# A change to a kernel

A Trainium2 kernel in Tile. Each change is traced through the code before it is run; then its result is given, and at the end why.

## The inputs

From the reference program:

~~~python
kernel_name = 'mk_conv_seq_d4_conv_nchw128_8b2629'
~~~

The reference program's inputs, by name, type and shape:

~~~text
x: float32 [4, 128, 64, 64]
L0_conv_Wq: float32 [128, 128]
L0_conv_bq: float32 [128]
L0_conv_Wk: float32 [128, 128]
L0_conv_bk: float32 [128]
L0_conv_Wv: float32 [128, 128]
L0_conv_bv: float32 [128]
L0_conv_gamma: float32 [1]
L1_conv_w_shift1: float32 [128, 128, 3, 3]
L1_conv_w_add1: float32 [128, 128, 3, 3]
L1_conv_bn1_gamma: float32 [128]
L1_conv_bn1_beta: float32 [128]
L1_conv_w_shift2: float32 [128, 128, 3, 3]
L1_conv_w_add2: float32 [128, 128, 3, 3]
L1_conv_bn2_gamma: float32 [128]
L1_conv_bn2_beta: float32 [128]
L2_conv_ln1_w: float32 [128]
L2_conv_ln2_w: float32 [128]
L2_conv_dw_w: float32 [64, 1, 3, 3]
L2_conv_dw_b: float32 [64]
L2_conv_qkvl_w: float32 [128, 64, 1, 1]
L2_conv_qkvl_b: float32 [128]
L2_conv_fc1_w: float32 [512, 128, 1, 1]
L2_conv_fc1_b: float32 [512]
L2_conv_pos_w: float32 [512, 1, 3, 3]
L2_conv_pos_b: float32 [512]
L2_conv_fc2_w: float32 [128, 512, 1, 1]
L2_conv_fc2_b: float32 [128]
L3_conv_illumination: float32 [2, 1, 32, 32]
L3_conv_gradient: float32 [2, 1, 32, 32]
L3_conv_illum_w: float32 [1, 129, 1, 1]
L3_conv_illum_b: float32 [1]
L3_conv_rms_w: float32 [128]
L3_conv_in_proj_w: float32 [512, 128]
L3_conv_conv_w: float32 [256, 1, 4]
L3_conv_conv_b: float32 [256]
L3_conv_x_proj_w: float32 [40, 256]
L3_conv_dt_proj_w: float32 [256, 8]
L3_conv_dt_proj_b: float32 [256]
L3_conv_A_log: float32 [256, 16]
L3_conv_A_b_log: float32 [256, 16]
L3_conv_D_param: float32 [256]
L3_conv_out_proj_w: float32 [128, 256]
L3_conv_ln_w: float32 [128]
L3_conv_ln_b: float32 [128]
L3_conv_alpha: float32 []
L3_conv_gamma: float32 []
~~~

## The kernel

This version passes the check below. Parts that the changes do not touch are left out, as marked.

~~~python
import math
from contextlib import ExitStack
from itertools import chain, islice
import concourse.bass as bass
import concourse.tile as tile
from concourse import mybir
from concourse._compat import with_exitstack
from concourse.masks import make_identity
F32 = mybir.dt.float32
BF16 = mybir.dt.bfloat16
U32 = mybir.dt.uint32
I32 = mybir.dt.int32
AF = mybir.ActivationFunctionType
ALU = mybir.AluOpType
AX = mybir.AxisListType
PSUM = bass.MemoryType.PSUM
DRAM = bass.MemoryType.DRAM
P = 128
# ... lines 19 to 24 left out
NB = N // BK
RB = BK // W
TAPS = 9
# ... lines 28 to 37 left out
    def __init__(self, nc, pool):
        self.pool = pool
        self.ident = pool.tile([P, P], F32, name="ident")
        make_identity(nc, self.ident)
        self.ones = pool.tile([P, P], F32, name="ones")
        nc.vector.memset(self.ones, 1.0)
        self.mean = pool.tile([P, P], F32, name="mean")
        nc.vector.memset(self.mean, 1.0 / P)
        self.eps = pool.tile([P, 1], F32, name="eps")
        nc.vector.memset(self.eps, 1e-5)
        self.one_col = pool.tile([P, 1], F32, name="one_col")
        nc.vector.memset(self.one_col, 1.0)
# ... lines 50 to 53 left out
        nc.scalar.activation(out, out, AF.Exp, scale=-0.5)
# ... lines 55 to 143 left out
                unit[u, "sum"] = sb.tile([P, BK], F32, tag="ssum", name=f"ssum{u}")
                nc.gpsimd.tensor_tensor(unit[u, "sum"], ets[u, 0], at, ALU.add)
            elif j > 1:
                nc.gpsimd.tensor_tensor(unit[u, "sum"], unit[u, "sum"], at, ALU.add)
# ... lines 148 to 155 left out
            nc.tensor.matmul(psm, cm.ones, unit[u, "sum"], start=True, stop=True)
# ... lines 157 to 169 left out
        for _ in keys_and_values(0):
# ... lines 171 to 173 left out
        units = B * NB
# ... lines 175 to 221 left out
        wqs = qp.tile([P, TAPS * P], F32, name=f"{tag}wqf")
# ... lines 223 to 225 left out
def thirds(tc, pool, x, name, bufs=2):
    nc, then = tc.nc, tc.keep_in_program_order
    parts = [pool.tile(x.shape, BF16, tag=f"third{i}", bufs=bufs, name=f"{name}_{i}") for i in range(3)]
    for i in range(2):
        then(nc.scalar.copy(parts[i], x))
        then(nc.vector.tensor_tensor(x if i == 0 else parts[2], x, parts[i], ALU.subtract))
    return parts
def shifted(tc, out, powers, parts, t):
    y, x = divmod(t, 3)
    for i, part in enumerate(parts):
        tc.keep_in_program_order(tc.nc.tensor.matmul(
            out, powers[:, t, :], part[:, y : y + RB, x : x + W],
            start=(t + i == 0), stop=(t == TAPS - 1 and i == 2),
        ))
# ... lines 240 to 242 left out
GROUPS = BK // P
TC = TAPS * P // 3
class Sparse:
    def __init__(self, tc, cm, ctx, w_add, tag, thirds=True):
        self.tc, self.cm, self.tag = tc, cm, tag
        self.raw = tc.keep_in_program_order
        nc = tc.nc
        cp = ctx.enter_context(tc.tile_pool(name=f"{tag}k", bufs=1))
# ... lines 251 to 263 left out
        nc.vector.tensor_reduce(self.high, self.wa, AX.X, ALU.max, negate=True)
        self.low = cp.tile([P, 1], F32, name=f"{tag}low")
        nc.vector.tensor_reduce(self.low, self.wa, AX.X, ALU.min, negate=True)
# ... lines 267 to 278 left out
        self.before = cp.tile([P, P], F32, name=f"{tag}before")
        nc.vector.tensor_scalar(self.before, self.place, self.lane, 1.0, ALU.subtract, ALU.is_gt)
        self.crowded = cp.tile([P, B * N // P], F32, name=f"{tag}crowded")
# ... lines 282 to 289 left out
        for h in range(0, P, W):
            for x in range(3):
                to, of = max(1 - x, 0), max(x - 1, 0)
# ... lines 293 to 327 left out
    def pools(self, ctx, r_bufs):
        def pool(name, bufs, **kw):
            return ctx.enter_context(self.tc.tile_pool(name=f"{self.tag}{name}", bufs=bufs, **kw))
        self.tp = pool("t", 1)
        self.kp = pool("q", 2)
# ... lines 333 to 337 left out
        self.ps_o = pool("po", 2, space=PSUM)
        self.ps_c = pool("pc", 1, space=PSUM)
# ... lines 340 to 342 left out
    def ranks(self, q, v):
        nc, then, u = self.tc.nc, self.tc.keep_in_program_order, f"{self.tag}{q}"
        shape = [P, BK]
# ... lines 346 to 359 left out
        nc, then, u = self.tc.nc, self.tc.keep_in_program_order, f"{self.tag}{q}"
# ... lines 361 to 367 left out
    def listed(self, q, v, near, counts):
        nc, then, u = self.tc.nc, self.tc.keep_in_program_order, f"{self.tag}{q}"
        small, data = [P, GROUPS], [P, GROUPS, TOP]
        def new(shape, name, dtype=F32):
# ... lines 372 to 378 left out
        count = new(small, "count")
        then(nc.vector.tensor_reduce(count, away.rearrange("p (j k) -> p j k", k=P), AX.X, ALU.add))
        then(nc.vector.tensor_scalar(count, count, 1.0 / FAR, float(P), ALU.mult, ALU.add))
        full = new(small, "full")
# ... lines 383 to 385 left out
        pb = self.ps_c.tile([P, 2, GROUPS], F32, tag="cv", name=f"pbase{u}")
        then(nc.tensor.matmul(pb[:, 0, :], self.before, full, start=True, stop=False, skip_group_check=True))
        then(nc.tensor.matmul(pb[:, 1, :], self.cm.ones, full, start=False, stop=True, skip_group_check=True))
        at, where = new(data, "at8"), new(data, "where", U32)
# ... lines 390 to 394 left out
        crowded = self.crowded[:, GROUPS * q : GROUPS * (q + 1)]
        then(nc.vector.tensor_scalar(crowded, pb[:, 1, :], float(P), None, ALU.is_gt))
        base = new(small, "base")
# ... lines 398 to 419 left out
        pl = self.ps_c.tile([P, GROUPS, FIELDS], F32, tag="cv", name=f"plist{u}")
# ... lines 421 to 427 left out
        for _ in range(AFTER):
            yield
        value, of = self.kp.tile(small, F32, tag="value", name=f"value{u}"), new([P, GROUPS, 2], "of")
# ... lines 431 to 446 left out
    def slots(self, q, v, key, ranks, size, tag, bufs):
        nc, then, u = self.tc.nc, self.tc.keep_in_program_order, f"{self.tag}{q}"
        n, nw = len(ranks), BK // size
        hot = self.kp.tile([P, n, BK], F32, tag=f"hot{tag}", bufs=bufs, name=f"hot{tag}{u}")
        at = self.kp.tile([P, n, nw], F32, tag=f"at{tag}", bufs=bufs, name=f"at{tag}{u}")
        step = 2
        for l0 in range(0, n, step):
            m = min(step, n - l0)
            hp = self.kp.tile([P, step, BK], F32, tag="hp", bufs=1, name=f"hp{tag}{u}_{l0}")
# ... lines 456 to 466 left out
    def totals(self, q, v, below):
        nc, then, u = self.tc.nc, self.tc.keep_in_program_order, f"{self.tag}{q}"
        sp = self.tp.tile([P, BK], F32, tag="t0", name=f"sp{u}")
        then(nc.vector.scalar_tensor_tensor(sp, below, 1.0, v, ALU.subtract, ALU.mult))
        yield
        pt = self.ps_c.tile([P, GROUPS], F32, tag="cv", name=f"ptot{u}")
        for j in range(GROUPS):
            then(nc.tensor.matmul(
                pt[:, j : j + 1], sp[:, bass.ts(j, P)], self.cm.one_col, start=(j == 0), stop=(j == GROUPS - 1),
                skip_group_check=True,
            ))
        for _ in range(AFTER):
            yield
        total = self.kp.tile([P, GROUPS], F32, tag="total", name=f"total{u}")
        then(nc.vector.tensor_copy(total, pt))
        yield total
    def distance(self, on_act, at, name, weights=None):
        nc, then = self.tc.nc, self.raw
# ... lines 485 to 514 left out
        nc, then = self.tc.nc, self.tc.keep_in_program_order
        ts = self.op.tile([P, TAPS * P], F32, tag="ts", name=f"ts{self.tag}{name}")
# ... lines 517 to 526 left out
    def combine(self, b, n, ts):
        for t in range(TAPS):
# ... lines 529 to 531 left out
            for row, m in spans:
# ... lines 533 to 537 left out
                of = (row - r) * W
# ... lines 539 to 544 left out
def sparse_adder(tc, cm, sp, x_d, wqs, stats, counts, p_d, y_d, tag):
    nc = tc.nc
    then = tc.keep_in_program_order
    with ExitStack() as ctx:
# ... lines 549 to 552 left out
        def fetch(q):
            if q >= blocks:
                return None
            b, k = divmod(q, NB)
            t = xin_pool.tile([P, RB + 2, HP], F32, tag="xin", name=f"{tag}xin{q}")
            then(nc.gpsimd.memset(t[:, :, 0:HP:HP - 1], 0.0))
            if k == 0:
                then(nc.gpsimd.memset(t[:, 0, 1 : 1 + W], 0.0))
            if k == NB - 1:
                then(nc.gpsimd.memset(t[:, RB + 1, 1 : 1 + W], 0.0))
            lo, hi = max(RB * k - 1, 0), min(RB * (k + 1) + 1, H)
            at = lo - (RB * k - 1)
            nc.sync.dma_start(t[:, at : at + hi - lo, 1 : 1 + W], rows(x_d[b])[:, lo:hi, :])
            return t
        near_ranks = [float(l + 1) for l in range(S_NEAR)]
        xins, parts, ready = {q: fetch(q) for q in range(2)}, {}, {}
# ... lines 569 to 572 left out
        def convolved(q):
            xins[q + 2] = fetch(q + 2)
            here = parts.pop(q)
            b, k = divmod(q, NB)
            pc = sp.ps_c.tile([P, BK], F32, tag="cv", name=f"{tag}pc{q}")
            for t in range(TAPS):
                shifted(tc, pc, wqs, here, t)
                yield
            split(q + 1)
            yield
            for _ in range(AFTER):
                yield
            v = pp.tile([P, BK], F32, tag="p", name=f"{tag}p{q}")
            then(nc.vector.tensor_scalar(v, pc, -1.0, None, ALU.mult))
            nc.sync.dma_start(p_d[b, :, bass.ts(k, BK)], v)
            yield v
        def found(q):
# ... lines 590 to 595 left out
            got = []
# ... lines 597 to 605 left out
        def finished(b, k):
            kind = 0 if k == 0 else 2 if k == NB - 1 else 1
# ... lines 608 to 613 left out
        for _ in found(0):
            pass
        groups = blocks * GROUPS
# ... lines 617 to 623 left out
        steps, due = iter(()), 0.0
        for m in range(groups):
            q, j = divmod(m, GROUPS)
            if j == 0:
                for _ in steps:
                    pass
                below, total, hot_n, at_n, value, lanes, hot_l = ready.pop(q)
                steps = found(q + 1) if q + 1 < blocks else iter(())
            def beside(of):
                nonlocal due
                for waits in list(ripe):
                    waits[0] -= 1
                    if waits[0] == 0:
                        finished(*waits[1:])
                        ripe.remove(waits)
                due += of * 88.0 / per
                while due >= 1.0:
                    due -= 1.0
                    next(steps, None)
# ... lines 643 to 645 left out
            for l in range(S_NEAR):
# ... lines 647 to 652 left out
                if l == 1 and waiting is not None:
# ... lines 654 to 657 left out
            waiting = (m, t, total[:, j : j + 1])
        combined(*waiting)
        for _, b, k in ripe:
            finished(b, k)
def sparse_rest(tc, cm, sp, left, stats, p_d, y_d, tag):
    nc = tc.nc
    F = 4
    with ExitStack() as ctx:
        bp = ctx.enter_context(tc.tile_pool(name=f"{tag}b", bufs=1))
        base = bp.tile([P, F], F32, name=f"{tag}base")
        for l in range(F):
            nc.vector.memset(base[:, l : l + 1], float(1 + l))
        with tc.For_i(0, left, F):
            with ExitStack() as inner_ctx:
# ... lines 672 to 674 left out
                for q in range(B * NB):
# ... lines 676 to 680 left out
                    of = sp.crowded[:, GROUPS * q : GROUPS * (q + 1)].unsqueeze(2).broadcast_to([P, GROUPS, P])
                    far4 = far.rearrange("p (j k) -> p j k", k=P)
                    nc.vector.tensor_tensor(far4, far4, of, ALU.mult)
                    *_, (hot, at) = sp.slots(f"r{q}", v, far, ranks, P, "f", 1)
                    for j in range(GROUPS):
                        m = GROUPS * q + j
                        t = sp.open_rows(f"r{m}")
                        for l in range(F):
                            r = sp.distance(l % 2 == 1, at[:, l, j : j + 1], f"r{m}_{l}")
                            sp.add_far(t, hot[:, l, bass.ts(j, P)], r, l == 0, l == F - 1)
                        n = m % (N // P)
                        sp.combine(b, n, sp.closed(t, f"r{m}", None))
                        for kk in sp.done(n):
                            y = sp.op.tile([P, BK], F32, tag="ev", name=f"{tag}y{b}_{kk}")
                            nc.sync.dma_start(y, y_d[b, :, bass.ts(kk, BK)])
                            nc.vector.tensor_tensor(y, y, sp.bank(b, kk), ALU.subtract)
                            nc.vector.bn_stats(stats[:, NB * b + kk, :], y)
                            nc.sync.dma_start(y_d[b, :, bass.ts(kk, BK)], y)
                nc.vector.tensor_scalar(base, base, float(F), None, ALU.add)
SPAN = N + P
PLAN = (
# ... lines 702 to 704 left out
    (10, ((25, 4), (24, 4), (21, 4), (18, 4), (14, 4), (10, 3), (2, 2), (2, 3), (0, 2), (0, 2))),
)
HELD = tuple(dense + len(packed) for dense, packed in PLAN)
MOST = max(HELD)
# ... lines 709 to 714 stand in the diff
    def __init__(self, rings):
        self.rings = rings
        self.start()
    def start(self):
        self.at = [0.0, 0.0]
        self.tensor = 0.0
        self.free = ([], [])
        self.made = []
# ... lines 723 to 738 left out
    def next(self):
        ends = []
        for e in range(2):
            ring, free = self.rings[e], self.free[e]
            nth = len(free) + sum(f == e for f in self.made) - ring
            late = free[nth] if nth >= 0 else 0.0
            ends.append(max(self.at[e], late) + self.MAKE[e])
        e = 1 if ends[1] < ends[0] else 0
        self.at[e] = ends[e]
        return e
    def used(self, e):
        self.made.append(e)
        self.tensor = max(self.tensor, self.at[e]) + self.USE
        if len(self.made) > 2:
            self.free[self.made.pop(0)].append(self.tensor)
class Paced:
    def __init__(self, tc, pace):
        self.of, self.pace = tc, pace
    def __getattr__(self, name):
        return getattr(self.of, name)
# ... lines 759 to 764 stand in the diff
        self.pace = Pace(RINGS)
        self.tc = Paced(tc, self.pace)
        nc = tc.nc
        self.rows_d, self.taps_d, self.every_d = rows_d, taps_d, every_d
        cp = ctx.enter_context(tc.tile_pool(name=f"{tag}z", bufs=1))
        self.ones = cp.tile([P, P], BF16, name=f"{tag}ones")
        nc.vector.memset(self.ones, 1.0)
# ... lines 772 to 780 left out
        nc.vector.tensor_scalar(self.level, self.lane, -1.0, float(P), ALU.mult, ALU.add)
        self.minus = cp.tile([P, 1], F32, name=f"{tag}minus")
        nc.vector.memset(self.minus, -1.0)
# ... lines 784 to 787 left out
        nc.gpsimd.iota(
            self.seat, [[1, 32 + P]], base=-32, channel_multiplier=0, allow_small_or_imprecise_dtypes=True
        )
        self.spot = cp.tile([P, 32], F32, name=f"{tag}spot")
        nc.gpsimd.iota(
            self.spot, [[1, 32]], base=0, channel_multiplier=0, allow_small_or_imprecise_dtypes=True
# ... lines 794 to 799 left out
        with tc.tile_pool(name=f"{tag}f", bufs=1) as fp:
# ... lines 801 to 804 left out
            for of in rows_d:
                nc.sync.dma_start(
                    of.rearrange("(r p) c -> p r c", p=P), far.unsqueeze(1).broadcast_to([P, SPAN // P, P])
                )
                nc.sync.dma_start(of[0:1, :], none)
    def pools(self, ctx):
        def pool(name, bufs, **kw):
            return ctx.enter_context(self.tc.tile_pool(name=f"{self.tag}{name}", bufs=bufs, **kw))
        self.bp = pool("b", 4)
        self.qp = pool("q", 1)
        self.xp = pool("x", 2)
# ... lines 816 to 822 stand in the diff
        self.ps_t = pool("pt", 5, space=PSUM)
        self.ps_o = pool("po", 2, space=PSUM)
        self.ps_c = pool("pc", 1, space=PSUM)
# ... lines 826 to 833 stand in the diff
        groups = N // P
        def fetch(k):
            t = self.xp.tile([P, RB + 2, HP], F32, tag="xin", name=f"xin{u}_{k}")
            then(nc.gpsimd.memset(t[:, :, 0:HP:HP - 1], 0.0))
            if k == 0:
                then(nc.gpsimd.memset(t[:, 0, 1 : 1 + W], 0.0))
            if k == NB - 1:
                then(nc.gpsimd.memset(t[:, RB + 1, 1 : 1 + W], 0.0))
            lo, hi = max(RB * k - 1, 0), min(RB * (k + 1) + 1, H)
            at = lo - (RB * k - 1)
# ... lines 844 to 850 stand in the diff
        classes, state = [], {"rank": None}
        def flagged(i, pc):
            v = self.ap.tile([P, BK], F32, tag="v", name=f"v{u}_{i}")
            then(nc.scalar.activation(v, pc, AF.Identity, scale=-1.0))
            flags = []
            for name, at, op in (("some", 0.0, ALU.not_equal), ("within", self.low, ALU.is_lt), ("over", self.high, ALU.is_le)):
                f = self.ap.tile([P, BK], BF16, tag=name, name=f"{name}{u}_{i}")
                if flags:
                    then(nc.vector.scalar_tensor_tensor(f, v, at, flags[0], op, ALU.mult))
                else:
# ... lines 861 to 882 stand in the diff
                rank, self.line, cls, 0.0 if i == 0 else state["rank"][:, BK - 1 : BK], ALU.mult, ALU.add
            ))
            state["rank"] = rank
# ... lines 886 to 944 stand in the diff
        then(nc.vector.tensor_copy(base, pb[:, 0:1]))
        whole = self.lp.tile([P, 1], I32, tag="a_whole", name=f"whole{u}")
        then(nc.vector.tensor_copy(whole, base))
        then(nc.vector.tensor_scalar(whole, whole, 127, None, ALU.bitwise_and))
        low = self.lp.tile([P, 1], F32, tag="a_low", name=f"low{u}")
        then(nc.vector.tensor_copy(low, whole))
# ... lines 951 to 957 stand in the diff
            then(nc.tensor.matmul(
# ... lines 959 to 968 stand in the diff
        then(nc.vector.tensor_copy(self.number[s], to))
        then(nc.vector.tensor_scalar(self.inside_held[s], to, float(HELD[s] * P - 1), None, ALU.min))
        away = self.lp.tile([P, groups], F32, tag="a_away", name=f"away{u}")
        then(nc.vector.tensor_scalar(away, to, 0.5, 1e6, ALU.is_lt, ALU.mult))
        target = self.qp.tile([P, groups], I32, tag="target", name=f"target{u}")
        then(nc.vector.tensor_tensor(target, to, away, ALU.add))
        yield
        key = f"rows{u}"
        for g in range(groups):
            i, j = divmod(g, groups // 4)
            ins = nc.gpsimd.indirect_dma_start(
                self.rows_d[s], bass.IndirectOffsetOnAxis(ap=target[:, g : g + 1], axis=0), turned[i][:, j, :], None,
                bounds_check=SPAN - 1, oob_is_err=False,
            )
            self.tc.declare_no_dep(ins.ins, group=key, reason="rows of their own")
            self.tc.add_to_no_dep_group(key, ins.ins)
            if g % 4 == 3:
# ... lines 986 to 1029 stand in the diff
        then(nc.vector.tensor_scalar(below, v, self.low, None, ALU.is_ge))
        dead = new([P, P], "dead")
        then(nc.vector.scalar_tensor_tensor(dead, v, self.high, below, ALU.is_le, ALU.max))
        yield
        masked = new([P, P], "masked")
        then(nc.vector.scalar_tensor_tensor(masked, dead, -FAR, v, ALU.mult, ALU.add))
        sp = new([P, P], "sp")
        then(nc.vector.scalar_tensor_tensor(sp, below, 0.5, v, ALU.subtract, ALU.mult))
        yield
        count = new([P, WINS], "count")
        then(nc.vector.tensor_reduce(count, dead.rearrange("p (w j) -> p w j", j=32), AX.X, ALU.add))
        then(nc.vector.tensor_scalar(count, count, -1.0, float(32 - slots), ALU.mult, ALU.add))
        then(nc.vector.tensor_scalar(count, count, 0.0, None, ALU.max))
# ... lines 1043 to 1053 stand in the diff
        for r in range(rounds):
            where = self.lp.tile([P, WINS, 8], U32, tag="where", name=f"where{u}_{r}")
            for w in range(WINS):
                part = masked[:, bass.ts(w, 32)]
                then(nc.vector.max(at[:, r, w, :], part))
                then(nc.vector.max_index(where[:, w, :], at[:, r, w, :], part))
                if r < rounds - 1:
                    then(nc.vector.match_replace(part, at[:, r, w, :], part, -FAR))
                yield
            then(nc.vector.tensor_copy(of[:, r], where))
# ... lines 1064 to 1073 stand in the diff
                hot = self.hp.tile([P, 8, WINS, 32], F32, tag="hot", name=f"hot{u}_{r}")
                then(nc.vector.tensor_tensor(
                    hot[:, :m], self.spot.unsqueeze(1).unsqueeze(1).broadcast_to([P, m, WINS, 32]),
                    of[:, r, :, :m].rearrange("p w l -> p l w").unsqueeze(3).broadcast_to([P, m, WINS, 32]),
                    ALU.is_equal,
                ))
                hots.append(hot)
                yield
        seats = new([P, WINS, kept + P], "seats", BF16)
        then(nc.vector.tensor_tensor(
            seats, self.seat[:, 32 - kept : 32 + P].unsqueeze(1).broadcast_to([P, WINS, kept + P]),
            base.unsqueeze(2).broadcast_to([P, WINS, kept + P]), ALU.is_equal,
        ))
        yield
        shape = [P, rounds, WINS, 8]
        valid = new(shape, "valid")
        then(nc.vector.tensor_scalar(valid, at, -FAR / 2, None, ALU.is_gt))
        val = new(shape, "val")
        then(nc.vector.tensor_tensor(val, at, valid, ALU.mult))
        yield
        what = new([*shape, FIELDS], "what", BF16)
        then(nc.vector.tensor_copy(what[..., 0], val))
        then(nc.vector.tensor_tensor(val, val, what[..., 0], ALU.subtract))
        yield
        then(nc.vector.tensor_copy(what[..., 1], val))
        then(nc.vector.tensor_tensor(what[..., 2], val, what[..., 1], ALU.subtract))
# ... lines 1100 to 1109 stand in the diff
            for l in range(kept):
                r, i = divmod(slots + l, 8)
                then(nc.tensor.matmul(
# ... lines 1113 to 1121 stand in the diff
        then(nc.vector.tensor_copy(meta, pl[:, :, 3:5]))
        self.taken = False
        lanes = self.kp.tile([P, WINS], I32, tag="lanes", name=f"lanes{u}")
        then(nc.vector.tensor_copy(lanes, meta[:, :, 1]))
        yield
        hot_l = self.kp.tile([P, WINS, 32], F32, tag="hotl", name=f"hotl{u}")
        then(nc.vector.tensor_tensor(
            hot_l, self.place[:, 0:32].unsqueeze(1).broadcast_to([P, WINS, 32]),
            meta[:, :, 0:1].broadcast_to([P, WINS, 32]), ALU.is_equal,
        ))
        got.extend((total, below, at, hots, value, lanes, hot_l))
    def sized(self, at, name, weights=None):
        on_act = self.pace.next()
        self.pace.used(on_act)
        return self.distance(on_act == 1, at, name, weights)
    def written(self, t, name, total, to):
        nc, then = self.tc.nc, self.tc.keep_in_program_order
        ts = self.op.tile([P, TAPS * P], F32, tag="ts", name=f"ts{self.tag}{name}")
        for y in range(3):
            if y:
                yield
            then(nc.scalar.activation(ts[:, bass.ts(y, TC)], t[y], AF.Identity, bias=total, scale=2.0))
# ... lines 1144 to 1162 left out
    def dense_unit(self, u, got, beside, after):
        v, total = got
# ... lines 1165 to 1173 left out
    def packed_unit(self, u, slots, got, beside, after):
        total, below, at, hots, value, lanes, hot_l = got
# ... lines 1176 to 1189 left out
        for g in range(4):
            d = self.sized(value[:, g : g + 1], f"{u}_l_{g}", weights[g])
            beside()
# ... lines 1193 to 1195 left out
        return t, total
    def outputs(self, s, number, taps_d, stats, y_d):
        nc, then = self.tc.nc, self.tc.keep_in_program_order
        groups = N // P
        def fetch(g):
            t = self.bp.tile([P, TAPS * P], F32, tag="big", name=f"tr{self.tag}{s}_{g}")
            nc.gpsimd.indirect_dma_start(
                t, None, taps_d, bass.IndirectOffsetOnAxis(ap=number[:, g : g + 1], axis=0)
            )
            return t
        def finished(b, k):
            kind = 0 if k == 0 else 2 if k == NB - 1 else 1
            o = self.op.tile([P, BK], F32, tag="ev", name=f"ev{self.tag}{b}_{k}")
            then(nc.vector.scalar_tensor_tensor(
                o, self.bank(b, k), -1.0, self.edge[:, kind].rearrange("p r w -> p (r w)"), ALU.mult, ALU.subtract
            ))
            then(nc.vector.bn_stats(stats[:, NB * b + k, :], o))
            nc.sync.dma_start(y_d[b, :, bass.ts(k, BK)], o)
        ahead = [fetch(g) for g in range(3)]
        due = []
# ... lines 1216 to 1225 stand in the diff
            yield
def sorted_adder(tc, cm, st, load, wqs, stats, y_d):
    nc = tc.nc
    with ExitStack() as ctx:
        st.pools(ctx)
        waiting = []
        def closed():
            if waiting and next(waiting[0], 1):
                waiting.pop()
        def kept(t, u, total, of_set, at):
            def to(ts):
                nc.sync.dma_start(st.taps_d[of_set][at : at + P, :], ts)
            return st.written(t, u, total, to)
        def opened(s):
            yield from st.arranged(s, wqs, load)
            arranged.add(s)
        arranged = set()
# ... lines 1243 to 1255 stand in the diff
        def prepared(item):
            s, g = item
            def rows(t):
                nc.sync.dma_start(t, st.rows_d[s][P * g : P * g + P, :])
            u = f"{s}_{g}"
            many, packed = PLAN[s]
            if g < many:
                return st.dense(u, rows, ready[item])
            slots, rounds = packed[g - many]
            at = s * MOST + 1 + g - many
            return st.packed(u, rows, slots, rounds, st.bad[:, at : at + 1], ready[item])
# ... lines 1267 to 1315 stand in the diff
                t, total = st.dense_unit(u, got, beside, closed)
            else:
                t, total = st.packed_unit(u, packed[g - many][0], got, beside, closed)
                at_work.pop(0)
            waiting.append(kept(t, u, total, s, P * g))
        st.tied()
        while waiting:
            closed()
        for _ in st.outputs(B - 1, st.inside_held[B - 1], st.taps_d[B - 1], stats, y_d):
            pass
def sorted_rest(tc, cm, st, again, stats, y_d):
    nc = tc.nc
    trips = SPAN // P
    with ExitStack() as ctx:
        bp = ctx.enter_context(tc.tile_pool(name="a2y", bufs=1))
        lanes = bp.tile([P, 1], I32, name="lanes_all")
        nc.vector.tensor_copy(lanes, st.lane)
        with tc.For_i(0, again, 1):
            with ExitStack() as inner_ctx:
                st.pools(inner_ctx)
                for s in range(B):
                    got = []
                    def rows(t):
# ... lines 1339 to 1343 left out
                    t, total = st.dense_unit(f"rest{s}", got, lambda: None, lambda: None)
# ... lines 1345 to 1372 left out
def layer1(ctx, tc, cm, w_shift1, w_add1, g1, b1, w_shift2, w_add2, g2, b2, x1d, p1d, y1d, y2d, rows_d, taps_d, every_d):
# ... lines 1374 to 1386 left out
    with ExitStack() as sparse_ctx:
        qp = sparse_ctx.enter_context(tc.tile_pool(name="a1w", bufs=1))
        wq1 = quantized(tc, qp, w_shift1, "a1")
        sp = Sparse(tc, cm, sparse_ctx, w_add1, "a1")
        sparse_adder(tc, cm, sp, x1d, wq1, stats1, counts, p1d, y1d, "a1")
        left = largest(tc, cm, lp, counts, "1", 1.0)
        sparse_rest(tc, cm, sp, nc.values_load(left, min_val=0, max_val=P), stats1, p1d, y1d, "a1r")
# ... lines 1394 to 1403 left out
    with ExitStack() as sorted_ctx:
        qp = sorted_ctx.enter_context(tc.tile_pool(name="a2w", bufs=1))
        wq2 = quantized(tc, qp, w_shift2, "a2")
        st = Sorted(tc, cm, sorted_ctx, w_add2, rows_d, taps_d, every_d, "a2")
        sorted_adder(tc, cm, st, normed, wq2, stats2, y2d)
        again = largest(tc, cm, lp, st.bad, "2", float(SPAN // P))
        sorted_rest(tc, cm, st, nc.values_load(again, min_val=0, max_val=SPAN // P), stats2, y2d)
# ... lines 1411 to 1414 left out
def together(main, beside, ratio):
    due = 0.0
    for _ in main:
# ... lines 1418 to 1421 left out
def layer2(tc, cm, xp, bn2, x1d, y2d, ln1, ln2, dw_w, dw_b, qkvl_w, qkvl_b, fc1_w, fc1_b, pos_w, pos_b, fc2_w, fc2_b):
# ... lines 1423 to 1425 left out
    then = tc.keep_in_program_order
    with ExitStack() as ctx:
        cp = ctx.enter_context(tc.tile_pool(name="l2c", bufs=1))
        big = ctx.enter_context(tc.tile_pool(name="l2b", bufs=1))
        sb = ctx.enter_context(tc.tile_pool(name="l2s", bufs=2))
        ps = ctx.enter_context(tc.tile_pool(name="l2p", bufs=3, space=PSUM))
        ps_a = ctx.enter_context(tc.tile_pool(name="l2a", bufs=1, space=PSUM))
        ps_f = ctx.enter_context(tc.tile_pool(name="l2f", bufs=1, space=PSUM))
        def load(shape, src, name, p0=0):
# ... lines 1435 to 1481 left out
        def residual(b, own=False):
# ... lines 1483 to 1500 left out
        def first_norm(b):
            hp = big.tile([P, HP, HP], F32, tag="hp", name=f"hp{b}")
# ... lines 1503 to 1510 left out
        def attention(b, ps_x, tag):
            x_all, hp = xp[b], hp_of.pop(b)
# ... lines 1513 to 1550 left out
            pt = ps_x.tile([P, 8, 64], F32, tag=tag, name=f"pt{b}")
# ... lines 1552 to 1581 left out
            st = sb.tile([P, 32], F32, tag="st", name=f"st{b}")
# ... lines 1583 to 1603 left out
        def feed_forward(b):
# ... lines 1605 to 1624 left out
            def on_tensor(half):
# ... lines 1626 to 1673 left out
            def convolution(half, c, side, per_tap, after):
                due = 0.0
# ... lines 1676 to 1687 left out
            for half in range(2):
# ... lines 1689 to 1694 left out
                dense = on_tensor(half)
# ... lines 1696 to 1721 left out
        def until(g, mark):
# ... lines 1723 to 1726 left out
        for _ in residual(0, own=True):
            pass
        cm.ln_and_exp(tc)
        for _ in first_norm(0):
# ... lines 1731 to 1733 left out
        for _ in second:
            pass
        ended = iter(())
        for b in range(B):
# ... lines 1738 to 1747 left out
            beside = attention(b + 1, ps_a, "at") if b < B - 1 else iter(())
            if b < B - 2:
                beside = chain(beside, residual(b + 2))
# ... lines 1751 to 1753 left out
        for _ in ended:
            pass
def resized(tc, maps, mat, out):
    nc = tc.nc
    with tc.tile_pool(name="rz", bufs=1) as sb, tc.tile_pool(name="rzp", bufs=2, space=PSUM) as ps:
# ... lines 1759 to 1764 left out
            pr = ps.tile([P, 2, 32], F32, tag="pr", name=f"rz_p{r}")
# ... lines 1766 to 1784 left out
):
    nc = tc.nc
    then = tc.keep_in_program_order
    with ExitStack() as ctx:
        cp = ctx.enter_context(tc.tile_pool(name="l3c", bufs=1))
        big = ctx.enter_context(tc.tile_pool(name="l3b", bufs=1))
        sb = ctx.enter_context(tc.tile_pool(name="l3s", bufs=2))
# ... lines 1792 to 1952 left out
        for _ in split(0):
            pass
        cm.ln_and_exp(tc)
        for _ in norm(0):
# ... lines 1957 to 2044 left out
        order = [(0, 0), (0, 1), (1, 0), (1, 1), (1, 1), (1, 0), (0, 1), (0, 0)]
        halves = [bass.ts(0, HL), bass.ts(1, HL)]
        st = {}
        by_image = {}
        then = tc.keep_in_program_order
# ... lines 2050 to 2188 left out
        last = len(tiles) - 1
# ... lines 2190 to 2205 left out
        steps = iter(())
# ... lines 2207 to 2296 left out
    cm = Common(nc, const)
# ... lines 2298 to 2303 left out
    with tc.tile_pool(name="xp", bufs=1) as xpool:
        xp = [xpool.tile([P, H, W], F32, name=f"x{b}") for b in range(B)]
# ... lines 2306 to 2399 left out
~~~

## The check

Each version is built for the chip and then run in the instruction-level simulator with its race detector on. The run must end, and the outputs must be finite and agree with the reference within bounds. A version can fail by a data race, a semaphore race, a deadlock, NaN or inf, wrong values, a read of memory that it has not written, or a refusal by the build. The simulator fills memory that was never written with NaN and refuses most reads of bytes that still belong to an earlier tile. Tile gives a tile its slot at its first write; tiles of one tag take their slots in the order in which the code first writes them, while other ready work may be reordered; a deadlock over slots is found when the kernel is built. The race detector takes semaphore waits and drains, with what follows from them, as order. Queue order serves between TensorE's matmuls and transposes, except in the row-tile case below; on another engine it does not order a compute instruction's write after an earlier compute instruction's read, whatever the distance. It also counts as data races, when nothing orders them, two engines on one PSUM bank and 32-partition quadrant, reads included; two matmuls from different row tiles of one tiling mode into one bank and quadrant; and two Pool instructions in which different Q7 cores both read or both write the same 16 partitions, the cores being counted from each operand's start partition. A wait on an engine's compute instruction covers its earlier compute instructions. Most reads of SBUF or PSUM bytes last written under another tensor's name are refused, padding included.

## Change 1, to the kernel above

~~~diff
--- before.py
+++ after.py
@@ -709,6 +709,8 @@
 WINS = P // 32
 LATE = 5
 RINGS = (6, 4)
+TENSOR = "tensor"
+BURST, HOLD, SWITCH = 24, 12, 0.8
 class Pace:
     MAKE = (0.78, 1.2)
     USE = 0.53
@@ -759,6 +761,22 @@
     def keep_in_program_order(self, inst):
         self.pace.charge(inst)
         return self.of.keep_in_program_order(inst)
+class Stream:
+    def __init__(self, work, item=None):
+        self.work, self.item = work, item
+        self.tensor, self.until, self.over = False, 0, False
+    def go(self, at):
+        was = self.tensor
+        token = next(self.work, StopIteration)
+        self.over = token is StopIteration
+        self.tensor = token is TENSOR
+        if was and not self.tensor:
+            self.until = at + HOLD
+    def step(self, at):
+        if self.over or self.tensor or at < self.until:
+            return False
+        self.go(at)
+        return True
 class Sorted(Sparse):
     def __init__(self, tc, cm, ctx, w_add, rows_d, taps_d, every_d, tag):
         super().__init__(tc, cm, ctx, w_add, tag, thirds=False)
@@ -816,7 +834,7 @@
         self.ap = pool("a", 2)
         self.kp = pool("k", 2)
         self.lp = pool("l", 1)
-        self.hp = pool("h", 6)
+        self.hp = pool("h", 7)
         self.rp, self.rings = pool("r", 4), RINGS
         self.gp = pool("g", 4)
         self.op = pool("o", 2)
@@ -826,8 +844,9 @@
         self.banks, self.begun = {}, set()
         self.taken = False
     def bank_c(self):
+        yield TENSOR
         while self.taken:
-            yield
+            yield TENSOR
         self.taken = True
     def arranged(self, s, wqs, load):
         nc, then, u = self.tc.nc, self.tc.keep_in_program_order, f"{self.tag}{s}"
@@ -844,7 +863,16 @@
             landed = load(s, lo, hi, t[:, at : at + hi - lo, 1 : 1 + W])
             def third():
                 landed()
-                return thirds(self.tc, self.xp, t, f"x3{u}_{k}", 1)
+                yield
+                parts = [
+                    self.xp.tile(t.shape, BF16, tag=f"third{i}", bufs=1, name=f"x3{u}_{k}_{i}") for i in range(3)
+                ]
+                for i in range(2):
+                    then(nc.scalar.copy(parts[i], t))
+                    yield
+                    then(nc.vector.tensor_tensor(t if i == 0 else parts[2], t, parts[i], ALU.subtract))
+                    yield
+                return parts
             return third
         order = self.qp.tile([P, groups], F32, tag="order", name=f"order{u}")
         turned = [self.bp.tile([P, groups // 4, P], F32, tag="big", name=f"turned{u}_{i}") for i in range(4)]
@@ -861,22 +889,19 @@
                     then(nc.vector.tensor_scalar(f, v, at, None, op))
                 flags.append(f)
             return v, flags
-        def counted(i, v, flags):
+        def key_of(i, flags):
             key = self.ps_o.tile([P, BK], F32, tag="out", name=f"key{u}_{i}")
             for j, (by, f) in enumerate(zip((self.ones, self.weight, self.unweight), flags)):
                 then(nc.tensor.matmul(key, by, f, start=(j == 0), stop=(j == 2)))
-            yield
-            for _ in range(LATE):
-                yield
+            return key
+        def classed(i, key):
             whole = self.ap.tile([P, BK], I32, tag="whole", bufs=1, name=f"whole{u}_{i}")
             then(nc.scalar.activation(whole, key, AF.Identity, bias=self.under))
             yield
-            turn = self.ps_o.tile([P, GROUPS, P], F32, tag="out", name=f"turn{u}_{i}")
-            for j in range(GROUPS):
-                then(nc.tensor.transpose(turn[:, j, :], v[:, bass.ts(j, P)], self.cm.ident))
             then(nc.vector.tensor_scalar(whole, whole, 8, None, ALU.logical_shift_right))
             cls = self.qp.tile([P, BK], BF16, tag=f"cls{i}", name=f"cls{u}_{i}")
             then(nc.vector.tensor_scalar(cls, whole, float(P), self.level, ALU.min, ALU.is_equal))
+            classes.append(cls)
             yield
             rank = self.ap.tile([P, BK], F32, tag="rank", name=f"rank{u}_{i}")
             then(nc.vector.tensor_tensor_scan(
@@ -886,59 +911,69 @@
             yield
             own = self.ap.tile([P, BK], F32, tag="own", bufs=1, name=f"own{u}_{i}")
             then(nc.vector.tensor_tensor(own, rank, cls, ALU.mult))
-            classes.append(cls)
-            for _ in range(LATE - 2):
-                yield
-            each = groups // 4 // GROUPS
-            then(nc.scalar.copy(turned[i // each][:, GROUPS * (i % each) : GROUPS * (i % each + 1), :], turn))
-            yield own
-        def placed(i, own):
+            return own
+        def turn_of(i, v):
+            turn = self.ps_o.tile([P, GROUPS, P], F32, tag="out", name=f"turn{u}_{i}")
+            for j in range(GROUPS):
+                then(nc.tensor.transpose(turn[:, j, :], v[:, bass.ts(j, P)], self.cm.ident))
+            return turn
+        def place_of(i, own):
             pr = self.ps_o.tile([P, GROUPS], F32, tag="out", name=f"pr{u}_{i}")
             for j in range(GROUPS):
                 then(nc.tensor.matmul(
                     pr[:, j : j + 1], own[:, bass.ts(j, P)], self.cm.one_col, start=(j == 0),
                     stop=(j == GROUPS - 1), skip_group_check=True,
                 ))
-            for _ in range(LATE):
-                yield
-            then(nc.vector.tensor_copy(order[:, GROUPS * i : GROUPS * (i + 1)], pr))
-            yield
-        ahead = [fetch(0)()]
-        last = None
+            return pr
+        each = groups // 4 // GROUPS
+        coming = fetch(0)
+        here = yield from coming()
+        v = flags = pc = None
         for i in range(NB + 1):
-            own = None
+            if i + 1 < NB:
+                coming = fetch(i + 1)
             if i < NB:
-                here = ahead.pop(0)
-                if i + 1 < NB:
-                    coming = fetch(i + 1)
                 pc = self.ps_o.tile([P, BK], F32, tag="out", name=f"pc{u}_{i}")
-            count = counted(i - 1, *last) if last else iter(())
-            for t in range(TAPS):
+            def convolved(y):
                 if i < NB:
-                    shifted(self.tc, pc, wqs, here, t)
-                    yield
-                if t >= 3:
-                    for _ in range(2):
-                        own = next(count, None) or own
-                        yield
-            for o in count:
-                own = o or own
+                    for t in range(3 * y, 3 * y + 3):
+                        shifted(self.tc, pc, wqs, here, t)
+            yield TENSOR
+            if i:
+                key = key_of(i - 1, flags)
+            convolved(0)
+            yield
+            if i:
+                own = yield from classed(i - 1, key)
+                yield TENSOR
+                turn = turn_of(i - 1, v)
+                convolved(1)
+                yield
+                then(nc.scalar.copy(turned[(i - 1) // each][:, GROUPS * ((i - 1) % each) : GROUPS * ((i - 1) % each + 1), :], turn))
+                yield TENSOR
+                pr = place_of(i - 1, own)
+                convolved(2)
+                yield
+                then(nc.vector.tensor_copy(order[:, GROUPS * (i - 1) : GROUPS * i], pr))
+            else:
+                yield TENSOR
+                convolved(1)
+                yield
+                yield TENSOR
+                convolved(2)
+                yield
+            if i < NB:
+                v, flags = flagged(i, pc)
                 yield
             if i + 1 < NB:
-                ahead.append(coming())
-            if i < NB:
-                last = i, *flagged(i, pc)
-                last = last[1:]
-            yield
-            if own is not None:
-                yield from placed(i - 1, own)
+                here = yield from coming()
         rank = state["rank"]
+        yield TENSOR
         pb = self.ps_o.tile([P, 2], F32, tag="out", name=f"pb{u}")
         total = rank[:, BK - 1 : BK]
         then(nc.tensor.matmul(pb[:, 0:1], self.before, total, start=True, stop=False, skip_group_check=True))
         then(nc.tensor.matmul(pb[:, 1:2], self.cm.ones, total, start=False, stop=True, skip_group_check=True))
-        for _ in range(LATE):
-            yield
+        yield
         bad = self.bad[:, s * MOST : s * MOST + 1]
         then(nc.vector.tensor_scalar(bad, pb[:, 1:2], float(HELD[s] * P - 1), None, ALU.is_gt))
         base = self.lp.tile([P, 1], F32, tag="a_base", name=f"base{u}")
@@ -951,7 +986,7 @@
         two = self.lp.tile([P, 2], BF16, tag="a_two", name=f"two{u}")
         then(nc.vector.tensor_tensor(two[:, 0:1], base, low, ALU.subtract))
         then(nc.vector.tensor_copy(two[:, 1:2], low))
-        yield
+        yield TENSOR
         pd = self.ps_o.tile([P, groups, 2], F32, tag="out", name=f"pd{u}")
         for g in range(groups):
             i, j = divmod(g, GROUPS)
@@ -959,10 +994,7 @@
                 pd[:, g, :], classes[i][:, bass.ts(j, P)], two, start=(g == 0), stop=(g == groups - 1),
                 skip_group_check=True,
             ))
-            if j == GROUPS - 1:
-                yield
-        for _ in range(LATE):
-            yield
+        yield
         to = self.lp.tile([P, groups], F32, tag="a_to", name=f"to{u}")
         then(nc.vector.tensor_reduce(to, pd, AX.X, ALU.add))
         then(nc.vector.tensor_tensor(to, to, order, ALU.add))
@@ -986,44 +1018,31 @@
                 yield
     def loaded(self, u, rows):
         nc, then = self.tc.nc, self.tc.keep_in_program_order
-        t = self.ap.tile([P, P], F32, tag="lr", name=f"lr{u}")
+        t = self.ap.tile([P, P], F32, tag="lr", bufs=3, name=f"lr{u}")
         rows(t)
-        yield
-        yield
+        for _ in range(LATE):
+            yield
         yield from self.bank_c()
         pv = self.ps_c.tile([P, P], F32, tag="cv", name=f"pv{u}")
         then(nc.tensor.transpose(pv, t, self.cm.ident))
-        for _ in range(LATE):
-            yield
+        yield
         v = self.kp.tile([P, P], F32, tag="vc", bufs=4, name=f"vc{u}")
         then(nc.scalar.copy(v, pv))
         self.taken = False
-        yield v
-    def summed(self, u, of, by, scale):
+        return t, v
+    def dense(self, u, rows, got):
         nc, then = self.tc.nc, self.tc.keep_in_program_order
-        yield from self.bank_c()
-        pt = self.ps_c.tile([P, 1], F32, tag="cv", name=f"pt{u}")
-        then(nc.tensor.matmul(pt, of, by, start=True, stop=True))
-        for _ in range(LATE):
-            yield
+        t, v = yield from self.loaded(u, rows)
         total = self.kp.tile([P, 1], F32, tag="total", bufs=6, name=f"total{u}")
-        then(nc.vector.tensor_scalar(total, pt, scale, None, ALU.mult))
-        self.taken = False
-        yield total
-    def dense(self, u, rows, got):
-        for v in self.loaded(u, rows):
-            if v is None:
-                yield
-        for total in self.summed(u, v, self.minus, 1.0):
-            if total is None:
-                yield
+        then(nc.vector.tensor_reduce(total, t, AX.X, ALU.add))
+        then(nc.vector.tensor_scalar(total, total, -1.0, None, ALU.mult))
         got.extend((v, total))
+        yield
     def packed(self, u, rows, slots, rounds, bad, got):
         nc, then = self.tc.nc, self.tc.keep_in_program_order
         kept = 8 * rounds - slots
-        for v in self.loaded(u, rows):
-            if v is None:
-                yield
+        _, v = yield from self.loaded(u, rows)
+        yield
         def new(shape, name, dtype=F32):
             return self.lp.tile(shape, dtype, tag=name, name=f"{name}{u}")
         below = self.kp.tile([P, P], F32, tag="below", name=f"below{u}")
@@ -1043,11 +1062,16 @@
         full = new([P, WINS], "full")
         then(nc.vector.tensor_scalar(full, count, float(kept), 1000.0, ALU.is_gt, ALU.mult))
         then(nc.vector.tensor_tensor(full, full, count, ALU.add))
-        yield
         yield from self.bank_c()
-        pb = self.ps_c.tile([P, 2, WINS], F32, tag="cv", name=f"pbase{u}")
-        then(nc.tensor.matmul(pb[:, 0, :], self.before, full, start=True, stop=False, skip_group_check=True))
-        then(nc.tensor.matmul(pb[:, 1, :], self.cm.ones, full, start=False, stop=True, skip_group_check=True))
+        pb = self.ps_c.tile([P, 2 * WINS + 1], F32, tag="cv", name=f"pbase{u}")
+        then(nc.tensor.matmul(pb[:, 0:WINS], self.before, full, start=True, stop=False, skip_group_check=True))
+        then(nc.tensor.matmul(
+            pb[:, WINS : 2 * WINS], self.cm.ones, full, start=False, stop=False, skip_group_check=True
+        ))
+        then(nc.tensor.matmul(
+            pb[:, 2 * WINS : 2 * WINS + 1], sp, self.cm.one_col, start=False, stop=True, skip_group_check=True
+        ))
+        yield
         at = self.kp.tile([P, rounds, WINS, 8], F32, tag="at", name=f"at{u}")
         of = new([P, rounds, WINS, 8], "of")
         hots = []
@@ -1064,10 +1088,12 @@
             yield
             if r == 0:
                 crowded = new([P, WINS], "crowded")
-                then(nc.vector.tensor_scalar(crowded, pb[:, 1, :], float(P), None, ALU.is_gt))
+                then(nc.vector.tensor_scalar(crowded, pb[:, WINS : 2 * WINS], float(P), None, ALU.is_gt))
                 then(nc.vector.tensor_reduce(bad, crowded, AX.X, ALU.max))
                 base = new([P, WINS], "base")
-                then(nc.vector.scalar_tensor_tensor(base, crowded, 1000.0, pb[:, 0, :], ALU.mult, ALU.add))
+                then(nc.vector.scalar_tensor_tensor(base, crowded, 1000.0, pb[:, 0:WINS], ALU.mult, ALU.add))
+                total = self.kp.tile([P, 1], F32, tag="total", bufs=6, name=f"total{u}")
+                then(nc.vector.tensor_scalar(total, pb[:, 2 * WINS : 2 * WINS + 1], 2.0, None, ALU.mult))
                 self.taken = False
             if 8 * r < slots:
                 m = min(8, slots - 8 * r)
@@ -1100,10 +1126,6 @@
         yield
         then(nc.vector.scalar_tensor_tensor(what[..., 3], of, 1.0, valid, ALU.add, ALU.mult))
         then(nc.vector.tensor_scalar(what[..., 4], valid, self.lane, None, ALU.mult))
-        yield
-        for total in self.summed(u, sp, self.cm.one_col, 2.0):
-            if total is None:
-                yield
         yield from self.bank_c()
         pl = self.ps_c.tile([P, WINS, FIELDS], F32, tag="cv", name=f"plist{u}")
         for w in range(WINS):
@@ -1113,9 +1135,7 @@
                     pl[:, w, :], seats[:, w, kept - l : kept - l + P], what[:, r, w, i, :],
                     start=(w + l == 0), stop=(w == WINS - 1 and l == kept - 1), skip_group_check=True,
                 ))
-            yield
-        for _ in range(LATE):
-            yield
+        yield
         value = self.kp.tile([P, WINS], F32, tag="value", name=f"value{u}")
         then(nc.vector.tensor_reduce(value, pl[:, :, 0:3], AX.X, ALU.add))
         meta = new([P, WINS, 2], "meta")
@@ -1216,10 +1236,13 @@
         for g in range(groups):
             b, n = s, g
             ts = ahead.pop(0)
+            if g == 0:
+                for _ in range(2 * BURST):
+                    yield
+            yield TENSOR
             self.combine(b, n, ts)
             if g + 3 < groups:
                 ahead.append(fetch(g + 3))
-            yield
             yield
             for k in self.done(n):
                 finished(b, k)
@@ -1243,13 +1266,10 @@
         for _ in opened(0):
             pass
         items = []
-        units = {}
         for s, (many, packed) in enumerate(PLAN):
-            start = len(items)
             for i in range(len(packed)):
                 lo, hi = many * i // len(packed), many * (i + 1) // len(packed)
                 items += [(s, g) for g in (*range(lo, hi), many + (i * 7) % len(packed))]
-            units[s] = 4 * sum(32 if g < many else packed[g - many][0] + 1 for _, g in items[start:])
         def is_dense(item):
             return item[1] < PLAN[item[0]][0]
         ready = {item: [] for item in items}
@@ -1267,49 +1287,52 @@
         packs = [item for item in items if not is_dense(item)]
         solid = [item for item in items if is_dense(item)]
         at_work, nexts = [], []
-        side = iter(())
-        due = {"side": 0.0, "pack": 0.0, "next": 0.0}
+        side = Stream(iter(()))
+        made = 0
         def begin():
             if packs and len(at_work) < 2 and packs[0][0] in arranged:
-                at_work.append((packs[0], prepared(packs.pop(0))))
+                at_work.append(Stream(prepared(packs[0]), packs.pop(0)))
             if solid and not nexts and solid[0][0] in arranged:
-                nexts.append((solid[0], prepared(solid.pop(0))))
-        def step(of):
-            for item, work in of:
-                if not ready[item]:
-                    next(work, None)
-                    return
+                nexts.append(Stream(prepared(solid[0]), solid.pop(0)))
+        def due():
+            return [stream for stream in at_work if not ready[stream.item]][:1] + nexts
+        def burst():
+            before = st.pace.tensor
+            for stream in (*due(), side):
+                if stream.tensor:
+                    stream.go(made)
+            if st.pace.tensor > before:
+                st.pace.tensor += SWITCH
+        def beside():
+            nonlocal made
+            made += 1
+            if made % BURST == 0:
+                burst()
+                return
+            begin()
+            side.step(made)
+            for stream in reversed(due()):
+                if stream.step(made):
+                    break
         for at, item in enumerate(items):
             s, g = item
             many, packed = PLAN[s]
             if at == 0 or items[at - 1][0] != s:
-                for _ in side:
+                for _ in side.work:
                     pass
-                streams, steps = [], 0
+                streams = []
                 if s + 1 < B:
                     streams.append(opened(s + 1))
-                    steps += 8 * (25 + 3 * LATE) + 30
                 if s > 0:
                     streams.append(st.outputs(s - 1, st.inside_held[s - 1], st.taps_d[s - 1], stats, y_d))
-                    steps += 32 * 3
-                side = chain(*streams)
+                side = Stream(chain(*streams))
             begin()
             while not ready[item]:
-                step(at_work)
-                step(nexts)
+                for stream in due():
+                    stream.go(made)
             if is_dense(item):
                 nexts.clear()
                 begin()
-            def beside():
-                for kind, rate in (("side", 1.05 * steps / units[s]), ("pack", 48.0 * len(packed) / units[s]), ("next", 0.25)):
-                    due[kind] += rate
-                    while due[kind] >= 1.0:
-                        due[kind] -= 1.0
-                        if kind == "side":
-                            next(side, None)
-                        else:
-                            begin()
-                            step(at_work if kind == "pack" else nexts)
             u = f"{s}_{g}"
             got = ready[item]
             if is_dense(item):
~~~

### Trace

1. Hunks in order.
 - Constants `TENSOR`, `BURST, HOLD, SWITCH`.
 - `Stream` wraps a generator and stalls it on the `TENSOR` token.
 - Pool `h` goes from 6 to 7 slots.
 - `bank_c` yields `TENSOR` while the one `ps_c` bank is taken.
 - `fetch.third` becomes a generator over `third0..2` (bufs 1).
 - `counted`/`placed` become `key_of`, `classed`, `turn_of`, `place_of`, all in `ps_o` tag `out` (2 banks).
 - The loop over `NB + 1` is rewritten, as are the waits around `pb` and `pd`.
 - `lr` gets bufs 3. `summed` is removed. The dense total becomes a Vector reduce. The packed total becomes column 8 of `pb`.
 - `outputs` yields 48 times at g == 0, then `TENSOR` before each `combine`.
 - `sorted_adder` schedules by `Stream`, `burst` and a new `beside`.

2. Do the two `out` banks suffice in `arranged`? For i=0, `pc_0` takes A and `flagged` reads it. For i=1, `key_0` is written first and takes B. `convolved(0)` then writes `pc_1` in A, free once `flagged(0)` has read it. `whole` reads `key_0`, so `turn_0` gets B. The scalar copy reads `turn_0`, so `pr_0` gets B. `order` copies `pr_0`, then `flagged(1)` reads `pc_1`. A middle trip is the same. For i=NB there is no `pc`. Never more than two are live, and each wait is on an instruction written earlier. Slots come from a free pool, so `pr_0` need not take the bank of `pc_1`.

3. Do the closures read the right values? `convolved` uses `here`, `pc`, `i` of the current trip and is called within that trip. `v, flags` are reassigned only after `turn_of(i - 1, v)`. `here = yield from coming()` comes after `convolved(2)`, so the single `third` slots are released by matmuls already written. `coming` at i=0 is `fetch(1)`, and its last use is at i=NB-2.

4. Is the dense total the same number? Before, `matmul(pt, v, minus)` gave -sum_k v[k,m], with v the transpose of t, which is -sum_k t[m,k]. Now `tensor_reduce(total, t, AX.X, ALU.add)` is followed by a multiply by -1.0, both over SBUF fp32. The values agree up to rounding. The reader of `lr` on Vector is written at once, so 3 slots cover one dense and one packed stream.

5. `pb` is [P, 9] with WINS = 4. The first matmul has `start=True` and clears the bits of the bank. The second and third write disjoint columns 4:8 and 8:9 without start; the Trainium skill's PSUM page says that a matmul overwrites where the bit is clear. The product `sp`ᵀ·`one_col` with scale 2.0 equals the old `summed`. `self.taken = False` comes after `crowded`, `base` and `total` have been read. That use is legal.

6. Can `taken` stall for ever? A holder is a packed or dense stream. In `while not ready[item]` both are advanced by `go`, without regard to tokens, and each holder releases before it becomes ready. The side stream does not use `bank_c` in the printed lines. No cycle appears.

7. Do the hot slots suffice? The visible plan has slots 25,24,21,18,14,10,2,2,0,0, giving hots 4,3,3,3,2,2,1,1,0,0. The order (i*7)%10 ends with index 3 (3 hots), and a next image starting with 25 needs 4: 3+4=7, which the new size holds. The `total` ring needs about 5 of 6. Growth is 4096 bytes for `hot` and 512 for `lr`; the total cannot be formed.

8. Program order of the DRAM traffic around `taps_d`. The writer is `nc.sync.dma_start(st.taps_d[of_set][at : at + P, :], ts)`, inside `kept`. It runs only when `closed()` has advanced `written` through its yields: `for y in range(3): if y: yield` gives at least two, so at least three calls. `waiting.append(kept(...))` happens after a unit ends, so the last unit of image s-1 is still unwritten when image s begins. The reader is `ahead = [fetch(g) for g in range(3)]`, which runs at the first `next` of `outputs(s - 1, ...)`.

9. When does that first `next` come? For 1 <= s < B-1 the side stream starts with `opened(s + 1)`, a long run of steps, so the pending writer finishes first. For s = B-1 `streams` holds only `outputs(B - 2)`. The new `beside` does `made += 1`, tests `made % BURST`, then calls `side.step(made)`. The fresh `Stream` has `tensor` False and `until` 0, so it goes at once. The removed `units` formula counted 4*32 besides per dense unit and 4*(slots+1) per packed unit, all multiples of 4, so the first `made` of an image is 1 mod 4 and never a multiple of 24. The three gathers are therefore written at the very first `beside` of image B-1.

10. Does the 48-step wait help? `if g == 0: for _ in range(2 * BURST): yield` stands after `ahead = [...]`. It delays `combine`, not the gathers.

11. Did the earlier version avoid this? Its rate for the last image was 1.05*96/1784 = 0.057 (units: 4*(320+126) = 1784). Starting from zero, the first side step came at about the 18th `beside`, unless a remainder was carried. That delay is what the change removes.

12. Could `after` finish the writer before the first `beside`? The bodies of `dense_unit` and of the packed loop are left out. It would take three or more `closed()` calls before the first distance. The printed tail of `packed_unit` calls `beside()` directly after `sized`. The explicit `while waiting: closed()` before the final `outputs` shows that the writes must be flushed first, and no such flush stands before the side stream.

13. Consequence: Tile derives dependencies in program order, so the write is placed after the gather (WAR) and there is no race. The gather for 384 positions of image B-2 reads rows of `taps_d[B-2]` at sorted places. Some almost surely fall among the 128 rows of that last unit, which no printed line has written before. Those bytes are NaN, and they go through `combine` into `y_d`.

14. Weighing: the PSUM ring, totals and bank token close. The `taps_d` gather before its last write is fixed by emission order, on every schedule, with only the hidden unit bodies able to alter it. SBUF growth is a lesser risk. The forecast is a read of DRAM never written, which would also show up as NaN.

Verdict before the run: it reads memory that it has not written, or goes out of bounds (chance of passing: 35 in 100).

### Result

The version produced NaN or inf.

~~~text
NonfiniteError: taps_d2_66 has 9216 nan elements, 6.25% of the runs that the gather moves
~~~

## Trying a fix

Steps 8, 9 and 13 find this: taps_d2_66 is the store of image 2, gathered before its last unit is written. The 9216 NaN elements are 8 rows of TAPS * P = 1152, and 6.25% is 8 of 128 rows. The gathers must follow that writer.

~~~diff
--- before.py
+++ after.py
@@ -1297,4 +1297,7 @@
         def due():
             return [stream for stream in at_work if not ready[stream.item]][:1] + nexts
+        def settled(writers):
+            while any(work in waiting for work in writers):
+                yield
         def burst():
             before = st.pace.tensor
@@ -1325,4 +1328,5 @@
                     streams.append(opened(s + 1))
                 if s > 0:
+                    streams.append(settled(list(waiting)))
                     streams.append(st.outputs(s - 1, st.inside_held[s - 1], st.taps_d[s - 1], stats, y_d))
                 side = Stream(chain(*streams))
~~~

`settled` holds `outputs` until `closed` has exhausted the writer pending at the boundary, so the gathers follow its DMA. It adds no tile. It cannot loop in the later drain if, as is likely, each unit finishes the previous writer. With 32 combines at 24 calls each plus the wait, about 840 of 1784 calls suffice in the last image. A race or wrong value hidden by the NaN remains the main risk. Chance of passing: 80 in 100.

The patched version passed the check.

The run confirms that tracing the gathers behind the pending writer removes the NaN; it was not run on a chip. The patch cures the fault, tied to that writer and not to a step count. It gives up the gathers' place at the first `beside` of the last image. "If, as is likely, each unit finishes the previous writer" was a guess at left-out bodies. The final `outputs` already has its flush.

## Why change 1 failed

The rule that decides comes from the message and the code: a gather sees only writes placed before it in program order, so a row whose write is traced later is read unfilled. The two printed yields of `written`, driven only by `closed()`, put that write well behind the end of its unit.

Before the change the rate 1.05 * 96 / 1784 put the first side step of the last image at the 18th `beside` at the latest; the old `due` was set once before the loop over `items`, so a remainder from the image before could bring it earlier. That protection was a count, not an explicit order. On a chip (not run) the gather would fetch whatever DRAM held and give wrong taps.

The trace in hindsight. The cause was reached. Steps 8 to 10 decided it: pending writer, image B-1 with only `outputs`, gathers ahead of the 48 yields. Recounted: 4*(320+126) = 1784, a rate of 0.0565, the 18th call from a remainder of zero; 4096 and 512 bytes of growth.

Step 1 puts `classed` in `ps_o` under the tag `out` with the others; its tiles come from `ap` and `qp`, and only `key_of`, `turn_of` and `place_of` take an `out` bank there. The end of step 13, "they go through `combine` into `y_d`", was not reached: the run stopped at the gather itself.

Steps 9 and 12 leaned on left-out unit bodies. Step 7 assumed that an image not printed in `PLAN` has the same ending or start. The result settles the doubt of step 12: too few `closed()` calls come before the first side step. The pass of the patched version bears out the conclusions on PSUM, bank token and slots, as far as the check sees them.

To carry over. When a scheduler of interleaved generators is replaced, find for each read, such as a DRAM gather, the last deferred write of the same bytes and count calls until both are traced. A delay or a wait for the writer must stand before the read, not between it and its use.
